# A change to a kernel

A Trainium2 kernel in raw Bass. Each change is traced through the code before it is run; then its result is given, and at the end why.

## The inputs

From the reference program:

~~~python
kernel_name = 'mk_adaln_d1_jaxref_r8_e801e7'
~~~

The reference program's inputs, by name, type and shape:

~~~text
L0_attn_x: float32 [16, 256, 128]
L0_attn_W_qkv: float32 [128, 384]
L0_attn_b_qkv: float32 [384]
L0_attn_W_out: float32 [128, 128]
L0_attn_b_out: float32 [128]
L0_ffn_weight: float32 [128, 128]
L0_ffn_bias: float32 [128]
L0_c: float32 [16, 128]
L0_wmod: float32 [128, 768]
~~~

## The kernel

This version passes the check below. Parts that the changes do not touch are left out, as marked.

~~~python
from contextlib import ExitStack
import concourse.bass as bass
from concourse import mybir
F32 = mybir.dt.float32
F32R = mybir.dt.float32r
FP8 = mybir.dt.float8e4
ALU = mybir.AluOpType
ACT = mybir.ActivationFunctionType
AX_X = mybir.AxisListType.X
P = 128
NB = 16
T = 256
QT = T // P
E = 128
H = 16
D = E // H
BLK = 32
NBLK = QT * E // BLK
FP6_MAX = 7.5
SUB = 64.0
SCALE_FLOOR = 1e-30
LN_EPS = 1e-5
HALF = H // 2
QUAD = 4 * D
ROWS1 = 62
ROWS2 = 64
LEAD = 20
RING = 4
MODB_RING = 4
P1_BANKS = 3
P2_BANKS = 2
FIRST = 2
LAST = NB - 1
HEAD = [8 * (u // 8) + 2 * (u % 4) + (u % 8) // 4 for u in range(16)]
def adaln_block(nc, x, w_qkv, b_qkv, w_out, b_out, w_ffn, b_ffn, cond, w_mod, out):
    mod_rows_dram = nc.dram_tensor("mod_rows_dram", [NB, 4 * E], F32, kind="Internal").ap()
    q_dram = nc.dram_tensor("q_dram", [NB, 2, D, 2, HALF, T], F32, kind="Internal").ap()
    k_dram = nc.dram_tensor("k_dram", [NB, 2, D, 2, HALF, T], F32, kind="Internal").ap()
    with ExitStack() as ctx:
        def sb(name, shape, dt=F32):
            return ctx.enter_context(nc.sbuf_tensor(name, shape, dt))
        def ps(name, shape):
            return ctx.enter_context(nc.psum_tensor(name, shape, F32))
        def sem(name):
            return ctx.enter_context(nc.semaphore(name))
# ... lines 46 to 49 left out
        bqkv_col = sb("bqkv_col", [P, 3])
# ... lines 51 to 53 left out
        bffn_bc = sb("bffn_bc", [P, E])
# ... lines 55 to 70 left out
        wfT = sb("wfT", [P, E])
# ... lines 72 to 84 left out
        qk_full_sb = sb("qk_full_sb", [P, 2, T])
        qk_parts = sb("qk_parts", [P, 2, 2, 2, T], F32R)
        q_rows = sb("q_rows", [P, RING, HALF, T], F32R)
        k_rows = sb("k_rows", [P, RING, HALF, T], F32R)
# ... lines 89 to 99 left out
        modb = sb("modb", [P, MODB_RING, 4, E])
# ... lines 101 to 103 left out
        x1 = sb("x1", [P, QT, E])
# ... lines 105 to 115 left out
        hq = sb("hq", [P, QT, E], FP8)
        hd = sb("hd", [P, QT, E])
        hdT = sb("hdT", [P, T])
        wf_b = sb("wf_b", [P, E])
        bffn_b = sb("bffn_b", [P, E])
        x1b = sb("x1b", [P, QT, E])
        out_sb = sb("out_sb", [P, QT, E])
        ps_p1 = ps("ps_p1", [P, P1_BANKS, 512])
        ps_p2 = ps("ps_p2", [P, P2_BANKS, 512])
        ps_o = ps("ps_o", [P, 512])
        ps_post = ps("ps_post", [P, 512])[:, 0:T]
        ps_pre = ps("ps_pre", [P, 512])[:, 0:T]
        def ffn_psum(b):
            return ps_p1[:, 0, 0:T] if b == LAST - 1 else ps_post
# ... lines 130 to 132 left out
        last_f = [ps_p2[:, t, 0:P] for t in range(QT)]
# ... lines 134 to 168 left out
        q_saved = sem("q_saved")
        k_full = sem("k_full")
        k_saved = sem("k_saved")
        wqk_ready = sem("wqk_ready")
        first_high = sem("first_high")
        first_low = sem("first_low")
        low_ready = sem("low_ready")
        parts_stored = [sem("q_parts_stored"), sem("k_parts_stored")]
        laid_out = [[sem(f"laid_out{i}_{r}") for r in range(2)] for i in range(RING)]
        v_full = sem("v_full")
        v_saved = sem("v_saved")
        p1_full = sem("p1_full")
        max_done = sem("max_done")
        max_high = sem("max_high")
        max_split = sem("max_split")
        maxT_full = sem("maxT_full")
        maxT_saved = sem("maxT_saved")
        max_placed = [sem("max_placed0"), sem("max_placed1")]
        p2_full = sem("p2_full")
# ... lines 188 to 213 left out
        wf_b_ready = sem("wf_b_ready")
        bffn_b_ready = sem("bffn_b_ready")
        x1b_ready = sem("x1b_ready")
# ... lines 217 to 226 left out
        last_x1_ready = sem("last_x1_ready")
# ... lines 228 to 234 left out
        def wait(eng, *needs):
            for s, n in needs:
                if n > 0:
                    eng.wait_ge(s, n)
        def has(b):
            return 0 <= b < NB
        def at1(b, s):
            return divmod(16 * b + s + LEAD, 16)
        def has1(b, s):
            return has(at1(b, s)[0])
        STEPS = range(-2, NB + 3)
        x_tok = x.rearrange("b (p t) e -> p b t e", t=QT)
        out_tok = out.rearrange("b (p t) e -> p b t e", t=QT)
        def x_ready(c):
            return (x_in[c if c < 2 else c // 2 + 1 if c < 6 else 4], 16)
        def in_steps(c):
            return FIRST <= c < NB
        def modb_ready(b):
            return (modb_in[b % MODB_RING], 16 * (b // MODB_RING + 1))
        def centre2(eng, b):
            wait(eng, (rstd2_ready, b + 1))
            for n in range(QT):
                ins = eng.tensor_scalar(xh2[:, n, :], x1[:, n, :], nm2[:, n:n + 1], rstd2[:, n:n + 1],
                                        ALU.add, ALU.mult)
            ins.then_inc(norm2_steps, 1)
        def modulate2(eng, b):
            wait(eng, (norm2_steps, 2 * b + 1))
            eng.tensor_tensor(xm2[:, :, :], xh2[:, :, :],
                              modb[:, b % MODB_RING, 2:3, :].to_broadcast([P, QT, E]), ALU.mult
                              ).then_inc(norm2_steps, 1)
            wait(eng, (norm2_steps, 2 * b + 2))
            eng.tensor_tensor(h2[:, :, :], xm2[:, :, :],
                              modb[:, b % MODB_RING, 1:2, :].to_broadcast([P, QT, E]), ALU.add
                              ).then_inc(h2_ready, 1)
        def quantise(eng, b):
            blocks = lambda t: t[:, :, :].rearrange("p t (k n) -> p (t k) n", n=BLK)
            wait(eng, (scales_ready, b + 1), (hdT_full, b))
            eng.tensor_tensor(blocks(hq), blocks(h2), rs64[:, :].unsqueeze(2).to_broadcast([P, NBLK, BLK]),
                              ALU.mult, saturate=False).then_inc(hq_ready, 1)
            wait(eng, (hq_ready, b + 1))
            eng.tensor_tensor(blocks(hd), blocks(hq), sc64[:, :].unsqueeze(2).to_broadcast([P, NBLK, BLK]),
                              ALU.mult).then_inc(hd_ready, 1)
        def scale_x(eng, c):
            for n in range(QT):
                ins = eng.tensor_scalar(xhat[:, c % 2, n, :], x_all[:, c, n, :], nm1[:, c % 2, n:n + 1],
                                        rstd1[:, c % 2, n:n + 1], ALU.add, ALU.mult)
            ins.then_inc(xhat_ready, 1)
        def store_part(eng, c, kind, parts=range(2)):
            for u in parts:
                eng.dma_start((q_dram, k_dram)[kind][c, :, :, u].rearrange("r d i t -> (r d) i t"),
                              qk_parts[:, c % 2, kind, u, :].bitcast(F32)).then_inc(parts_stored[kind], 16)
        def lay_out(eng, c, kind, halves=range(2)):
            wait(eng, (parts_stored[kind], 32 * (c + 1)), (p2_full, 16 * (c - RING + 1)))
            if c < RING:
                eng.wait_ge(rows_filled[c], 2)
            for r in halves:
                part = (q_dram, k_dram)[kind][c, r].rearrange("d u i t -> d u (i t)")
                if kind == 0:
                    dst = q_rows[64 * r:64 * r + QUAD, c % RING, :, :].rearrange("a i t -> a (i t)")
                    eng.dma_start(dst.bitcast(F32), part.unsqueeze(2).to_broadcast([D, 2, 2, HALF * T])
                                  ).then_inc(laid_out[c % RING][r], 16)
                else:
                    for u in range(2):
                        dst = k_rows[64 * r + u:64 * r + QUAD:2, c % RING, :, :].rearrange("a i t -> a (i t)")
                        eng.dma_start(dst.bitcast(F32), part[:, u:u + 1, :].to_broadcast([D, 2, HALF * T])
                                      ).then_inc(laid_out[c % RING][r], 16)
        block = ctx.enter_context(nc.Block())
        @block.sync
        def _(sp):
# ... lines 304 to 318 left out
            def place_max(b, half):
                wait(sp, (maxT_saved, 2 * b + half + 1))
                for r in range(2):
                    sp.dma_start(q_rows[64 * r + ROWS1:64 * r + ROWS2, b % RING, 4 * half:4 * half + 4, :].bitcast(F32),
                                 maxT[8 * r:8 * r + 8, half, :].bitcast(F32)).then_inc(max_placed[half], 16)
            def load_modb(b):
                was = b - MODB_RING + 1
                wait(sp, (h2_ready, was), (wf_b_ready, was), (bffn_b_ready, was))
                sp.dma_start(modb[:, b % MODB_RING, :, :].rearrange("p a n -> p (a n)"),
                             mod_rows_dram[b:b + 1, :].to_broadcast([P, 4 * E])).then_inc(modb_in[b % MODB_RING], 16)
            def store(b):
                wait(sp, (out_ready, b + 1))
                sp.dma_start(out_tok[:, b:b + 1].rearrange("p a t e -> p (a t) e"), out_sb[:, :, :]
                             ).then_inc(out_stored, 16)
            sp.wait_ge(first_high, 1)
            store_part(sp, 0, 0, (0,))
            sp.wait_ge(first_low, 1)
            store_part(sp, 0, 0, (1,))
            lay_out(sp, 0, 0, (0,))
            lay_out(sp, 0, 1, (0,))
            sp.wait_ge(first_low, 3)
            store_part(sp, 1, 0)
            sp.wait_ge(first_low, 4)
            store_part(sp, 1, 1)
            for r in range(2):
                lay_out(sp, 1, 0, (r,))
                lay_out(sp, 1, 1, (r,))
            sp.dma_start(x_all[:, 4:6, :, :], x_tok[:, 4:6]).then_inc(x_in[3], 16)
            sp.wait_ge(rows_ready, 1)
            sp.dma_start(mod_rows_dram, mod_rows[:, :, :].rearrange("b a n -> b (a n)")).then_inc(rows_stored, 16)
            for b in range(-1, NB + 3):
                c = b + 3
                if b == -1:
# ... lines 352 to 359 left out
                if in_steps(c):
                    sp.wait_ge(low_ready, 2 * (c - FIRST) + 1)
                    store_part(sp, c, 0)
                    sp.wait_ge(low_ready, 2 * (c - FIRST) + 2)
# ... lines 364 to 372 left out
        def _(pool):
# ... lines 374 to 381 left out
            def fill(rows, slot, value):
                pool.memset(rows[:, slot, :, :].bitcast(F32), value).then_inc(rows_filled[slot], 1)
# ... lines 384 to 386 left out
            def split_max(b, half):
                wait(pool, (max_done, 16 * b + 8 * half + 8), (maxT_full, 2 * b + half))
                pool.tensor_copy(max_parts[:, :, :, 0, :], neg_max[:, half, :, :, :]).then_inc(max_high, 1)
                wait(pool, (max_high, 2 * b + half + 1))
                pool.tensor_tensor(max_parts[:, :, :, 1, :], neg_max[:, half, :, :, :],
                                   max_parts[:, :, :, 0, :].bitcast(F32), ALU.subtract).then_inc(max_split, 1)
            def invert_deviation1(c):
                wait(pool, (stats1_ready, c + 1))
                pool.tensor_tensor(rstd1[:, c % 2, :], ve1[:, c % 2, :], minus_half[:, :], ALU.pow
                                   ).then_inc(rstd1_ready, 1)
            def normalise1(c):
                invert_deviation1(c)
                wait(pool, (rstd1_ready, c + 1), (xT_full, c - 1))
                scale_x(pool, c)
            def low_part(c, kind, saved):
                wait(pool, (saved, 2 * (c - FIRST) + 2))
                pool.tensor_tensor(qk_parts[:, c % 2, kind, 1, :], qk_full_sb[:, kind, :],
                                   qk_parts[:, c % 2, kind, 0, :].bitcast(F32), ALU.subtract).then_inc(low_ready, 1)
            def invert_deviation(b):
                wait(pool, (stats2_ready, b + 1))
                pool.tensor_tensor(rstd2[:, :], ve2[:, :], minus_half[:, :], ALU.pow).then_inc(rstd2_ready, 1)
            def ffn_weights(b):
                wait(pool, (f_full, b), (x1b_ready, b))
                pool.tensor_tensor(wf_b[:, :], wfT[:, :], modb[:, b % MODB_RING, 3, :], ALU.mult
                                   ).then_inc(wf_b_ready, 1)
                pool.tensor_tensor(bffn_b[:, :], bffn_bc[:, :], modb[:, b % MODB_RING, 3, :], ALU.mult
                                   ).then_inc(bffn_b_ready, 1)
            def residual2(b):
                wait(pool, (bffn_b_ready, b + 1), (out_ready, b))
                pool.tensor_tensor(x1b[:, :, :], x1[:, :, :], bffn_b[:, :].unsqueeze(1).to_broadcast([P, QT, E]),
                                   ALU.add).then_inc(x1b_ready, 1)
            def attn_weights(b):
                wait(pool, modb_ready(b), (y_full, b - 1))
                pool.tensor_tensor(wout_b[:, b % 2, :], wout_sc[:, :], modb[:, b % MODB_RING, 0, :], ALU.mult
                                   ).then_inc(wout_b_ready, 1)
                pool.tensor_tensor(bias_b[:, :], attn_bias[:, :], modb[:, b % MODB_RING, 0, :], ALU.mult
                                   ).then_inc(bias_b_ready, 1)
                wait(pool, (bias_b_ready, b + 1), x_ready(b), (x1_ready, b - 1))
                pool.tensor_tensor(x_res[:, b % 2, :, :], x_all[:, b, :, :],
                                   bias_b[:, :].unsqueeze(1).to_broadcast([P, QT, E]), ALU.add
                                   ).then_inc(x_res_ready, 1)
            pool.wait_ge(small_ready, 1)
            invert_deviation1(0)
            invert_deviation1(1)
            pool.memset(v_aug[:, :, :, 0:3:2, D:2 * D], 1.0)
            pool.memset(v_aug[:, :, :, 1, :], 0.0).then_inc(pads_ready, 1)
            fill(k_rows, 1, 1.0)
            fill(q_rows, 2, 0.0)
            fill(k_rows, 2, 1.0)
            for b in STEPS:
                c = b + 3
                if b == 0:
                    pool.wait_ge(const_ready, 1)
                if has(b - 2):
                    ffn_weights(b - 2)
                    if b - 2 != LAST:
                        quantise(pool, b - 2)
                    residual2(b - 2)
                if has(b + 1):
                    split_max(b + 1, 0)
                if in_steps(c + 1):
                    normalise1(c + 1)
                if in_steps(c):
                    low_part(c, 0, q_saved)
                    low_part(c, 1, k_saved)
                if has(b):
                    attn_weights(b)
                if has(b + 1):
                    split_max(b + 1, 1)
                if has(b - 1):
                    invert_deviation(b - 1)
# ... lines 458 to 461 left out
        def _(act):
            def fill(rows, slot, scale, bias):
                act.activation(rows[:, slot, :, :], ident[:, 0:1].to_broadcast([P, HALF * T]).rearrange(
                    "p (i t) -> p i t", i=HALF), ACT.Copy, scale=scale, bias=bias).then_inc(rows_filled[slot], 1)
            act.dma_start(x_all[:, 0:1, :, :], x_tok[:, 0:1]).then_inc(x_in[0], 16)
            act.wait_ge(c_full, 1)
# ... lines 468 to 476 left out
            def save_hT(c):
                wait(act, (xT_full, c + 1), (v_full, c - 2))
                act.activation(hT[:, c % 3, :], ps_pre[:, :], ACT.Identity, scale=scaleT[:, c:c + 1],
                               bias=shiftT[:, c:c + 1]).then_inc(hT_saved, 1)
            def first_qk(c, kind, full):
                wait(act, (full, c + 1))
                act.activation(qk_parts[:, c % 2, kind, 0, :], ps_p2[:, kind, 0:T], ACT.Identity,
                               bias=bqkv_col[:, kind:kind + 1]).then_inc(first_high, 1)
            def save_qk(c, kind, full, saved):
                wait(act, (full, c + 1), (low_ready, 2 * (c - FIRST - 1) + kind + 1),
                     (parts_stored[kind], 32 * (c - 1)))
                bias = bqkv_col[:, kind:kind + 1]
                act.activation(qk_full_sb[:, kind, :], ps_pre[:, :], ACT.Identity, bias=bias).then_inc(saved, 1)
                act.activation(qk_parts[:, c % 2, kind, 0, :], ps_pre[:, :], ACT.Identity, bias=bias
                               ).then_inc(saved, 1)
            def save_v(b):
                wait(act, (v_full, b + 1), (pv_done, 4 * (b - 1)))
                act.activation(v_aug[:, b % 2, :, 0:3:2, 0:D],
                               ps_pre[:, :].rearrange("p (n r d) -> p n r d", r=2, d=D), ACT.Copy
                               ).then_inc(v_saved, 1)
            def save_maxT(b, half):
                wait(act, (maxT_full, 2 * b + half + 1), (max_placed[half], 32 * b))
                act.activation(maxT[:, half, :], ps_pre[0:16, 0:T], ACT.Copy).then_inc(maxT_saved, 1)
            def exponentials(b, u):
                v = u // 4
                needs = [(p2_full, 16 * b + u + 1)]
                if u % 4 == 0:
                    needs.append((pv_done, 4 * b + v - 1))
                wait(act, *needs)
                act.activation(probs[:, v % 2, u % 4, :], ps_p2[:, (16 * b + u) % P2_BANKS, :], ACT.Exp).then_inc(exp_done, 1)
            def save_last(t, full, dst, src, saved, *before):
                wait(act, (full, t + 1), *before)
                act.activation(dst, src, ACT.Copy).then_inc(saved, 1)
            def save(b, full, reader, dst, src, saved, per=1):
                wait(act, (full, per * (b + 1)), (reader, b))
                act.activation(dst, src, ACT.Copy).then_inc(saved, 1)
            save_hT(0)
            act.wait_ge(bias_loaded, 16 * 3)
# ... lines 515 to 517 left out
            store_part(act, 0, 1, (0,))
            save_hT(1)
            act.wait_ge(first_low, 2)
            store_part(act, 0, 1, (1,))
            first_qk(1, 0, q_full)
            first_qk(1, 1, k_full)
            lay_out(act, 0, 0, (1,))
            lay_out(act, 0, 1, (1,))
            save_v(0)
            fill(q_rows, 3, 0.0, 0.0)
            fill(k_rows, 3, 0.0, 1.0)
            for b in STEPS:
                c = b + 3
                for s in range(16):
                    if has(b):
                        exponentials(b, s)
                    if s == 1 and b - 1 == LAST:
# ... lines 535 to 543 left out
                        save_qk(c, 0, q_full, q_saved)
                    if s == 5 and b - 1 == LAST:
                        for t in range(QT):
                            save_last(t, last_onT_full, onT[:, t * P:(t + 1) * P], last_turned[t], last_onT_saved,
                                      (y_full, LAST))
                        save(b - 2, hdT_full, f_full, hdT[:, :], ffn_psum(b - 2), hdT_saved)
                    elif s == 5 and has(b - 1):
                        save(b - 1, onT_full, y_full, onT[:, :], ps_post[:, :], onT_saved)
                    if s == 5 and in_steps(c):
                        save_qk(c, 1, k_full, k_saved)
                    if s == 7 and has(b + 1):
                        save_maxT(b + 1, 0)
                    if s == 9 and has(b + 1) and b >= 0:
                        save_v(b + 1)
                    if s == 13 and b - 2 == LAST:
                        for t in range(QT):
                            save_last(t, last_hdT_full, hdT[:, t * P:(t + 1) * P], last_turned[t], last_hdT_saved,
                                      (f_full, LAST))
                    elif s == 13 and has(b - 2) and b - 2 != LAST - 1:
# ... lines 563 to 566 left out
        def _(dve):
            done = [0]
            def step(ins):
                done[0] += 1
                ins.then_inc(dve_setup, 1)
                return done[0]
            dve.memset(q_rows[:, 0, :, :].bitcast(F32), 0.0).then_inc(rows_filled[0], 1)
            dve.wait_ge(small_ready, 1)
            def finish_stats(mv, nm, ve, aggregated, value):
                wait(dve, (aggregated, value))
                dve.tensor_tensor(nm[:, :], mv[:, :, 0], minus_one[:, :], ALU.mult)
                return dve.tensor_tensor(ve[:, :], mv[:, :, 1], eps[:, :], ALU.add)
            def stats1(c):
                wait(dve, x_ready(c))
                for n in range(QT):
                    ins = dve.bn_stats(st1[:, n, :], x_all[:, c, n, :])
                ins.then_inc(st1_done, 1)
            def aggregate1(c):
                wait(dve, (st1_done, c + 1), (xhat_ready, c - 1))
                for n in range(QT):
                    ins = dve.bn_aggr(mv1[:, n, :], st1[:, n, :])
                ins.then_inc(aggregated1, 1)
                finish_stats(mv1, nm1[:, c % 2], ve1[:, c % 2], aggregated1, c + 1).then_inc(stats1_ready, 1)
            def first_low_part(c, kind):
                wait(dve, (first_high, 2 * c + kind + 1))
                dve.scalar_tensor_tensor(qk_parts[:, c % 2, kind, 1, :], ps_p2[:, kind, 0:T],
                                         bqkv_col[:, kind:kind + 1], qk_parts[:, c % 2, kind, 0, :].bitcast(F32),
                                         ALU.add, ALU.subtract).then_inc(first_low, 1)
            def scale_first(c):
                wait(dve, (rstd1_ready, c + 1))
                for n in range(QT):
                    ins = dve.scalar_tensor_tensor(xhat[:, c % 2, n, :], x_all[:, c, n, :], nm1[:, c % 2, n:n + 1],
                                                   rstd1[:, c % 2, n:n + 1].to_broadcast([P, E]), ALU.add, ALU.mult)
                ins.then_inc(xhat_ready, 1)
            dve.wait_ge(cexp_ready, 1)
            n = step(dve.tensor_scalar(c_den[:, :], c_exp[:, :], 1.0, None, ALU.add))
            stats1(0)
            dve.wait_ge(dve_setup, n)
            n = step(dve.reciprocal(c_sig[:, :], c_den[:, :]))
            aggregate1(0)
            dve.wait_ge(dve_setup, n)
            dve.tensor_tensor(cT[:, :], ps_pre[:, 0:NB], c_sig[:, :], ALU.mult).then_inc(cT_ready, 1)
            scale_first(0)
            dve.wait_ge(mod_full, 1)
            dve.tensor_copy(shiftT[:, :], ps_post[:, 0:NB])
            dve.tensor_scalar(scaleT[:, :], ps_post[:, NB:2 * NB], 1.0, None, ALU.add).then_inc(modT_ready, 1)
            stats1(1)
            aggregate1(1)
# ... lines 615 to 654 left out
            def maxima(b, s):
                half, r, j = s // HALF, s % HALF // 4, s % 4
                needs = [(p1_full, 16 * b + s + 1)]
                if s % HALF == 0:
                    needs.append((max_split, 2 * (b - 1) + half + 1))
                wait(dve, *needs)
                dve.tensor_reduce(neg_max[:, half, :, r, j],
                                  ps_p1[:, (16 * b + s) % P1_BANKS, :].rearrange("p (q k) -> p q k", q=QT), AX_X,
                                  ALU.max, negate=True).then_inc(max_done, 1)
            def heads_out(t):
                return t.rearrange("p (t h c) -> p t h c", t=QT, c=2 * D)
            def invert(b):
                wait(dve, (o_full, b + 1))
                dve.reciprocal(inv_den[:, :, :], heads_out(ps_o[:, :])[:, :, :, D]).then_inc(den_ready, 1)
            def normalise(b):
                wait(dve, (den_ready, b + 1), (onT_full, b))
                dve.tensor_tensor(o_norm[:, :, :].rearrange("p t (h d) -> p (t h) d", d=D),
                                  ps_o[:, :].rearrange("p (n c) -> p n c", c=2 * D)[:, :, 0:D],
                                  inv_den[:, :, :].rearrange("p t h -> p (t h)").unsqueeze(2)
                                  .to_broadcast([P, QT * H, D]), ALU.mult).then_inc(o_ready, 1)
            def residual1(b):
                wait(dve, (y_full, b + 1), (x_res_ready, b + 1), (x1b_ready, b))
                dve.tensor_tensor(x1[:, :, :], ps_post[:, :].rearrange("p (t e) -> p t e", t=QT),
                                  x_res[:, b % 2, :, :], ALU.add).then_inc(x1_ready, 1)
                wait(dve, (x1_ready, b + 1))
                for n in range(QT):
                    ins = dve.bn_stats(st2[:, n, :], x1[:, n, :])
                ins.then_inc(st2_done, 1)
            def stats2(b):
                wait(dve, (st2_done, b + 1))
                for n in range(QT):
                    ins = dve.bn_aggr(mv2[:, n, :], st2[:, n, :])
                ins.then_inc(aggregated2, 1)
                finish_stats(mv2, nm2, ve2, aggregated2, b + 1).then_inc(stats2_ready, 1)
            def block_max(b):
                wait(dve, (h2_ready, b + 1), (hd_ready, b))
                dve.tensor_reduce(amax[:, :], h2[:, :, :].rearrange("p t (k n) -> p (t k) n", n=BLK), AX_X, ALU.max,
                                  apply_absolute_value=True).then_inc(amax_ready, 1)
            def block_scale(b):
                wait(dve, (amax_ready, b + 1))
                dve.scalar_tensor_tensor(sc64[:, :], amax[:, :], SUB / FP6_MAX, floor64[:, :], ALU.mult, ALU.max
                                         ).then_inc(sc_ready, 1)
            def block_inverse(b):
                wait(dve, (sc_ready, b + 1))
                dve.reciprocal(rs64[:, :], sc64[:, :]).then_inc(scales_ready, 1)
            def finish(b):
                wait(dve, (f_full, b + 1), (x1b_ready, b + 1), (out_stored, 16 * b))
                dve.tensor_tensor(out_sb[:, :, :], ffn_psum(b).rearrange("p (t e) -> p t e", t=QT),
                                  x1b[:, :, :], ALU.add).then_inc(out_ready, 1)
            def normalise_last(t):
                heads = last_o[t].rearrange("p (h c) -> p h c", c=2 * D)
                wait(dve, (last_o_full, t + 1))
                dve.reciprocal(inv_den[:, t, :], heads[:, :, D]).then_inc(last_den_ready, 1)
                wait(dve, (last_den_ready, t + 1), (onT_full, LAST))
                dve.tensor_tensor(o_norm[:, t, :].rearrange("p (h d) -> p h d", d=D), heads[:, :, 0:D],
                                  inv_den[:, t, :].unsqueeze(2).to_broadcast([P, H, D]), ALU.mult
                                  ).then_inc(last_o_ready, 1)
            def residual_last(t):
                wait(dve, (last_y_full, t + 1), (x_res_ready, NB), (x1b_ready, LAST))
                dve.tensor_tensor(x1[:, t, :], last_y[t], x_res[:, LAST % 2, t, :], ALU.add).then_inc(last_x1_ready, 1)
                wait(dve, (last_x1_ready, t + 1))
                dve.bn_stats(st2[:, t, :], x1[:, t, :]).then_inc(st2_done, 1)
            def stats2_last():
                wait(dve, (st2_done, LAST + QT))
                for n in range(QT):
                    ins = dve.bn_aggr(mv2[:, n, :], st2[:, n, :])
                ins.then_inc(aggregated2, 1)
                finish_stats(mv2, nm2, ve2, aggregated2, NB).then_inc(stats2_ready, 1)
            def modulate_last():
                wait(dve, (rstd2_ready, NB), modb_ready(LAST))
                for n in range(QT):
                    dve.scalar_tensor_tensor(xm2[:, n, :], x1[:, n, :], nm2[:, n:n + 1],
                                             modb[:, LAST % MODB_RING, 2, :], ALU.add, ALU.mult
                                             ).then_inc(last_scaled, 1)
                for n in range(QT):
                    wait(dve, (last_scaled, n + 1))
                    dve.scalar_tensor_tensor(h2[:, n, :], xm2[:, n, :], rstd2[:, n:n + 1],
                                             modb[:, LAST % MODB_RING, 1, :], ALU.mult, ALU.add
                                             ).then_inc(last_h2_ready, 1)
            def block_scales_last():
                wait(dve, (last_h2_ready, QT), (hd_ready, LAST))
                dve.tensor_reduce(amax[:, :], h2[:, :, :].rearrange("p t (k n) -> p (t k) n", n=BLK), AX_X, ALU.max,
                                  apply_absolute_value=True).then_inc(amax_ready, 1)
                block_scale(LAST)
                block_inverse(LAST)
            def quantise_last():
                blocks = lambda w, t: w[:, t, :].rearrange("p (k n) -> p k n", n=BLK)
                of = lambda w, t: w[:, t * (NBLK // QT):(t + 1) * (NBLK // QT)].unsqueeze(2).to_broadcast(
                    [P, NBLK // QT, BLK])
                wait(dve, (scales_ready, NB), (hdT_full, LAST))
                for t in range(QT):
                    dve.tensor_tensor(blocks(hq, t), blocks(h2, t), of(rs64, t), ALU.mult, saturate=False
                                      ).then_inc(last_hq_ready, 1)
                for t in range(QT):
                    wait(dve, (last_hq_ready, t + 1))
                    dve.tensor_tensor(blocks(hd, t), blocks(hq, t), of(sc64, t), ALU.mult).then_inc(last_hd_ready, 1)
            def finish_last(t):
                wait(dve, (last_f_full, t + 1), (x1b_ready, NB), (out_stored, 16 * LAST))
                ins = dve.tensor_tensor(out_sb[:, t, :], last_f[t], x1b[:, t, :], ALU.add)
                if t == QT - 1:
                    ins.then_inc(out_ready, 1)
            for b in STEPS:
                for s in range(16):
                    if has1(b, s):
                        maxima(*at1(b, s))
# ... lines 760 to 780 left out
                        aggregate1(b + 5)
                    if s == 9 and b - 1 == LAST:
                        for t in range(QT):
                            residual_last(t)
                        stats2_last()
                        finish(b - 2)
                        modulate_last()
                    elif s == 9 and has(b - 1):
                        residual1(b - 1)
                    if s == 10 and has(b - 1) and b - 1 != LAST:
                        stats2(b - 1)
        @block.tensor
        def _(pe):
            pe.wait_ge(ident_ready, 1)
            pe.wait_ge(c_loaded, 16)
            pe.transpose(ps_pre[:, 0:NB], c_sb[:, :], ident[0:NB, 0:NB]).then_inc(c_full, 1)
            pe.wait_ge(cT_ready, 1)
            pe.wait_ge(wmod_loaded, 16)
# ... lines 799 to 802 left out
            def before_scores1(b, s):
                wait(pe, (max_done, 16 * b + s + 1 - P1_BANKS))
                if s == 0 or s == 4:
                    wait(pe, (laid_out[b % RING][s // 4], 48 * (b // RING + 1)))
            def scores1(b, s, t):
                h = HEAD[s]
                r, i, slot = h % 2, h // 2, b % RING
                ins = pe.matmul(ps_p1[:, (16 * b + s) % P1_BANKS, t * T:(t + 1) * T],
                                q_rows[64 * r:64 * r + ROWS1, slot, i, t * P:(t + 1) * P],
                                k_rows[64 * r:64 * r + ROWS1, slot, i, :], start=True, stop=True)
                if t == QT - 1:
                    ins.then_inc(p1_full, 1)
            def before_scores2(b, u):
                wait(pe, (exp_done, 16 * b + u + 1 - P2_BANKS))
                if u % HALF == 0:
                    wait(pe, (max_placed[u // HALF], 32 * (b + 1)))
            def scores2(b, u, t):
                h = HEAD[u]
                r, i, slot = h % 2, h // 2, b % RING
                ins = pe.matmul(ps_p2[:, (16 * b + u) % P2_BANKS, t * T:(t + 1) * T],
                                k_rows[64 * r:64 * r + ROWS2, slot, i, t * P:(t + 1) * P],
                                q_rows[64 * r:64 * r + ROWS2, slot, i, :], start=True, stop=True)
                if t == QT - 1:
                    ins.then_inc(p2_full, 1)
            def values(b, v, tiles=range(QT)):
                half, r = v // 2, v % 2
                wait(pe, (exp_done, 16 * b + 4 * v + 4))
                if v == 0:
                    wait(pe, (v_saved, b + 1), (o_ready, b))
                for t in tiles:
                    for j in range(4):
                        at = v_aug[:, b % 2, t * (H // 2) + 4 * half + j, :, :].rearrange("p c d -> p (c d)")
                        ins = pe.matmul(ps_o[32 * j:32 * j + 32, half * T:(half + 1) * T],
                                        at[:, 2 * D * r:2 * D * r + 32], probs[:, v % 2, j, t * T:(t + 1) * T],
                                        start=(r == 0 and t == 0), stop=(r == 1 and t == QT - 1))
                if t == QT - 1:
                    ins.then_inc(pv_done, 1)
            def transpose_x(c, *before):
                wait(pe, (xhat_ready, c + 1), *before)
                for n in range(QT):
                    ins = pe.transpose(ps_pre[:, n * P:(n + 1) * P], xhat[:, c % 2, n, :], ident[:, :])
                ins.then_inc(xT_full, 1)
            def project_v(c, *before):
                wait(pe, (hT_saved, c + 1), *before)
                for t in range(QT):
                    ins = pe.matmul(ps_pre[:, t * P:(t + 1) * P], hT[:, c % 3, t * P:(t + 1) * P],
                                    wqkv_sb[:, 2 * E:3 * E], start=True, stop=True)
                ins.then_inc(v_full, 1)
            def project_qk(c, kind, full, dst, *before):
                wait(pe, (hT_saved, c + 1), *before)
                pe.matmul(dst, wqk_sb[:, kind, :], hT[:, c % 3, :], start=True, stop=True
                          ).then_inc(full, 1)
            def transpose_max(b, half, *before):
                wait(pe, (max_split, 2 * b + half + 1), *before)
                for t in range(QT):
                    ins = pe.matmul(ps_pre[0:2 * HALF, t * P:(t + 1) * P],
                                    max_parts[:, t, :, :, :].rearrange("p r a j -> p (r a j)"), ident_r[:, :],
                                    start=True, stop=True)
                ins.then_inc(maxT_full, 1)
            def transpose_o(b):
                wait(pe, (oT_saved, b + 1))
                for t in range(QT):
                    for half in range(2):
                        ins = pe.transpose(ps_o[:, t * T + half * P:t * T + (half + 1) * P],
                                           oT[:, half * T + t * P:half * T + (t + 1) * P], ident[:, :])
                ins.then_inc(o_full, 1)
            def transpose_norm(b):
                wait(pe, (o_ready, b + 1), (out_ready, b - 1))
                for t in range(QT):
                    ins = pe.transpose(ps_post[:, t * P:(t + 1) * P], o_norm[:, t, :], ident[:, :])
                ins.then_inc(onT_full, 1)
            def project_out(b):
                wait(pe, (onT_saved, b + 1), (wout_b_ready, b + 1))
                for t in range(QT):
                    ins = pe.matmul(ps_post[:, t * P:(t + 1) * P], onT[:, t * P:(t + 1) * P], wout_b[:, b % 2, :],
                                    start=True, stop=True)
                ins.then_inc(y_full, 1)
            def transpose_hd(b):
                wait(pe, (hd_ready, b + 1), (max_done, 16 * NB) if b == LAST - 1 else (x1_ready, b + 2))
                for t in range(QT):
                    ins = pe.transpose(ffn_psum(b)[:, t * P:(t + 1) * P], hd[:, t, :], ident[:, :])
                ins.then_inc(hdT_full, 1)
            def linear(b):
                wait(pe, (hdT_saved, b + 1), (wf_b_ready, b + 1))
                for t in range(QT):
                    ins = pe.matmul(ffn_psum(b)[:, t * P:(t + 1) * P], hdT[:, t * P:(t + 1) * P], wf_b[:, :],
                                    start=True, stop=True)
                ins.then_inc(f_full, 1)
            def transpose_o_last(t):
                wait(pe, (last_oT_saved, t + 1), (exp_done, 16 * NB))
                for half in range(2):
                    ins = pe.transpose(last_o[t][:, half * P:(half + 1) * P],
                                       oT[:, half * T + t * P:half * T + (t + 1) * P], ident[:, :])
                ins.then_inc(last_o_full, 1)
            def transpose_norm_last(t):
                wait(pe, (last_o_ready, t + 1), (max_done, 16 * NB))
                pe.transpose(last_turned[t], o_norm[:, t, :], ident[:, :]).then_inc(last_onT_full, 1)
            def project_out_last(t):
                wait(pe, (last_onT_saved, t + 1), (wout_b_ready, NB),
                     (maxT_saved, 2 * NB) if t == 0 else (out_ready, LAST - 1))
                pe.matmul(last_y[t], onT[:, t * P:(t + 1) * P], wout_b[:, LAST % 2, :], start=True, stop=True
                          ).then_inc(last_y_full, 1)
            def transpose_hd_last(t):
                wait(pe, (last_hd_ready, t + 1))
                pe.transpose(last_turned[t], hd[:, t, :], ident[:, :]).then_inc(last_hdT_full, 1)
            def linear_last(t):
                wait(pe, (last_hdT_saved, t + 1), (wf_b_ready, NB))
                pe.matmul(last_f[t], hdT[:, t * P:(t + 1) * P], wf_b[:, :], start=True, stop=True
                          ).then_inc(last_f_full, 1)
            transpose_x(0)
            pe.wait_ge(wqk_ready, 1)
            project_qk(0, 0, q_full, ps_p2[:, 0, 0:T])
            project_qk(0, 1, k_full, ps_p2[:, 1, 0:T])
            transpose_x(1, (hT_saved, 1))
            project_qk(1, 0, q_full, ps_p2[:, 0, 0:T], (first_low, 1))
            project_qk(1, 1, k_full, ps_p2[:, 1, 0:T], (first_low, 2))
            pe.wait_ge(wmod_rows_loaded, 16)
            pe.matmul(ps_o[0:NB, :], cT[:, :], wmod_sb[:, 2 * E:6 * E], start=True, stop=True).then_inc(rows_full, 1)
            pe.wait_ge(bv_ready, 1)
            pe.wait_ge(wfd_ready, 1)
            pe.transpose(ps_post[:, 0:E], wf_d[:, :], ident[:, :])
            pe.matmul(ps_post[:, E:2 * E], bv_bc[:, :], wout_sc[:, :], start=True, stop=True).then_inc(const_full, 1)
            project_v(0, (hT_saved, 2))
            for b in STEPS:
# ... lines 927 to 934 left out
                for s in range(0, 16, 2):
# ... lines 936 to 952 left out
                            transpose_o_last(t)
                    elif s == 2 and has(b - 1):
                        transpose_o(b - 1)
                    if s == 2 and pre:
                        project_qk(c, 0, q_full, ps_pre[:, :])
                    if s == 4 and pre:
                        project_qk(c, 1, k_full, ps_pre[:, :], (q_saved, 2 * (c - FIRST + 1)))
                    if s == 4 and b - 1 == LAST:
                        for t in range(QT):
                            transpose_norm_last(t)
                        transpose_hd(b - 2)
                    elif s == 4 and has(b - 1):
                        transpose_norm(b - 1)
                    if s == 6 and has(b):
                        values(b, 0)
                    if s == 6 and has(b + 1):
                        transpose_max(b + 1, 0, (k_saved, 2 * (c - FIRST + 1)) if pre else (maxT_saved, 2 * (b + 1)))
                    if s == 8 and b - 1 == LAST:
                        for t in range(QT):
                            project_out_last(t)
                        linear(b - 2)
                    elif s == 8 and has(b - 1):
                        project_out(b - 1)
# ... lines 976 to 993 left out
_INS = ['L0_attn_x', 'L0_attn_W_qkv', 'L0_attn_b_qkv', 'L0_attn_W_out', 'L0_attn_b_out', 'L0_ffn_weight',
        'L0_ffn_bias', 'L0_c', 'L0_wmod']
_OUTS = [((16, 256, 128), 'float32')]
def kernel(**inputs):
# ... lines 998 to 1003 left out
    for name in _INS:
        a = _np.ascontiguousarray(inputs[name])
        arrays[f"in_{name}_dram"] = a
        args.append(nc.dram_tensor(f"in_{name}_dram", a.shape, _mybir.dt.from_np(a.dtype), kind="ExternalInput").ap())
    for i, (shape, dtype) in enumerate(_OUTS):
        dt = _mybir.dt.from_np(_np.dtype(dtype))
        args.append(nc.dram_tensor(f"out_{i}_dram", shape, dt, kind="ExternalOutput").ap())
# ... lines 1011 to 1015 left out
~~~

## The check

Each version is built for the chip and then run in the instruction-level simulator with its race detector on. The run must end, and the outputs must be finite and agree with the reference within bounds. A version can fail by a data race, a semaphore race, a deadlock, NaN or inf, wrong values, a read of memory that it has not written, or a refusal by the build. The simulator fills memory that was never written with NaN and refuses most reads of bytes that still belong to an earlier tile. The race detector takes semaphore waits and drains, with what follows from them, as order. Queue order serves between TensorE's matmuls and transposes, except in the row-tile case below; on another engine it does not order a compute instruction's write after an earlier compute instruction's read, whatever the distance. It also counts as data races, when nothing orders them, two engines on one PSUM bank and 32-partition quadrant, reads included; two matmuls from different row tiles of one tiling mode into one bank and quadrant; and two Pool instructions in which different Q7 cores both read or both write the same 16 partitions, the cores being counted from each operand's start partition. A wait on an engine's compute instruction covers its earlier compute instructions. Most reads of SBUF or PSUM bytes last written under another tensor's name are refused, padding included.

## Change 1, to the kernel above

~~~diff
--- before.py
+++ after.py
@@ -119,6 +119,9 @@
         wf_b = sb("wf_b", [P, E])
         bffn_b = sb("bffn_b", [P, E])
         x1b = sb("x1b", [P, QT, E])
+        last_wf = sb("last_wf", [P, E])
+        last_bffn = sb("last_bffn", [P, E])
+        last_x1b = sb("last_x1b", [P, QT, E])
         out_sb = sb("out_sb", [P, QT, E])
         ps_p1 = ps("ps_p1", [P, P1_BANKS, 512])
         ps_p2 = ps("ps_p2", [P, P2_BANKS, 512])
@@ -172,6 +175,7 @@
         wqk_ready = sem("wqk_ready")
         first_high = sem("first_high")
         first_low = sem("first_low")
+        high_ready = sem("high_ready")
         low_ready = sem("low_ready")
         parts_stored = [sem("q_parts_stored"), sem("k_parts_stored")]
         laid_out = [[sem(f"laid_out{i}_{r}") for r in range(2)] for i in range(RING)]
@@ -334,15 +338,10 @@
             store_part(sp, 0, 0, (0,))
             sp.wait_ge(first_low, 1)
             store_part(sp, 0, 0, (1,))
-            lay_out(sp, 0, 0, (0,))
-            lay_out(sp, 0, 1, (0,))
-            sp.wait_ge(first_low, 3)
-            store_part(sp, 1, 0)
-            sp.wait_ge(first_low, 4)
-            store_part(sp, 1, 1)
-            for r in range(2):
-                lay_out(sp, 1, 0, (r,))
-                lay_out(sp, 1, 1, (r,))
+            for c in range(FIRST):
+                for r in range(2):
+                    lay_out(sp, c, 0, (r,))
+                    lay_out(sp, c, 1, (r,))
             sp.dma_start(x_all[:, 4:6, :, :], x_tok[:, 4:6]).then_inc(x_in[3], 16)
             sp.wait_ge(rows_ready, 1)
             sp.dma_start(mod_rows_dram, mod_rows[:, :, :].rearrange("b a n -> b (a n)")).then_inc(rows_stored, 16)
@@ -398,8 +397,11 @@
                 invert_deviation1(c)
                 wait(pool, (rstd1_ready, c + 1), (xT_full, c - 1))
                 scale_x(pool, c)
-            def low_part(c, kind, saved):
-                wait(pool, (saved, 2 * (c - FIRST) + 2))
+            def split_part(c, kind, saved):
+                n = 2 * (c - FIRST) + kind + 1
+                wait(pool, (saved, c - FIRST + 1), (parts_stored[kind], 32 * (c - 1)))
+                pool.tensor_copy(qk_parts[:, c % 2, kind, 0, :], qk_full_sb[:, kind, :]).then_inc(high_ready, 1)
+                wait(pool, (high_ready, n))
                 pool.tensor_tensor(qk_parts[:, c % 2, kind, 1, :], qk_full_sb[:, kind, :],
                                    qk_parts[:, c % 2, kind, 0, :].bitcast(F32), ALU.subtract).then_inc(low_ready, 1)
             def invert_deviation(b):
@@ -411,6 +413,10 @@
                                    ).then_inc(wf_b_ready, 1)
                 pool.tensor_tensor(bffn_b[:, :], bffn_bc[:, :], modb[:, b % MODB_RING, 3, :], ALU.mult
                                    ).then_inc(bffn_b_ready, 1)
+            def ffn_weights_last():
+                gate = modb[:, LAST % MODB_RING, 3, :]
+                pool.tensor_tensor(last_wf[:, :], wfT[:, :], gate, ALU.mult).then_inc(wf_b_ready, 1)
+                pool.tensor_tensor(last_bffn[:, :], bffn_bc[:, :], gate, ALU.mult).then_inc(bffn_b_ready, 1)
             def residual2(b):
                 wait(pool, (bffn_b_ready, b + 1), (out_ready, b))
                 pool.tensor_tensor(x1b[:, :, :], x1[:, :, :], bffn_b[:, :].unsqueeze(1).to_broadcast([P, QT, E]),
@@ -428,27 +434,26 @@
             pool.wait_ge(small_ready, 1)
             invert_deviation1(0)
             invert_deviation1(1)
+            fill(k_rows, 1, 1.0)
             pool.memset(v_aug[:, :, :, 0:3:2, D:2 * D], 1.0)
             pool.memset(v_aug[:, :, :, 1, :], 0.0).then_inc(pads_ready, 1)
-            fill(k_rows, 1, 1.0)
-            fill(q_rows, 2, 0.0)
-            fill(k_rows, 2, 1.0)
             for b in STEPS:
                 c = b + 3
                 if b == 0:
                     pool.wait_ge(const_ready, 1)
-                if has(b - 2):
+                if has(b - 2) and b - 2 != LAST:
                     ffn_weights(b - 2)
-                    if b - 2 != LAST:
-                        quantise(pool, b - 2)
+                    quantise(pool, b - 2)
                     residual2(b - 2)
+                if b - 1 == LAST:
+                    ffn_weights_last()
                 if has(b + 1):
                     split_max(b + 1, 0)
                 if in_steps(c + 1):
                     normalise1(c + 1)
                 if in_steps(c):
-                    low_part(c, 0, q_saved)
-                    low_part(c, 1, k_saved)
+                    split_part(c, 0, q_saved)
+                    split_part(c, 1, k_saved)
                 if has(b):
                     attn_weights(b)
                 if has(b + 1):
@@ -483,11 +488,8 @@
                 act.activation(qk_parts[:, c % 2, kind, 0, :], ps_p2[:, kind, 0:T], ACT.Identity,
                                bias=bqkv_col[:, kind:kind + 1]).then_inc(first_high, 1)
             def save_qk(c, kind, full, saved):
-                wait(act, (full, c + 1), (low_ready, 2 * (c - FIRST - 1) + kind + 1),
-                     (parts_stored[kind], 32 * (c - 1)))
-                bias = bqkv_col[:, kind:kind + 1]
-                act.activation(qk_full_sb[:, kind, :], ps_pre[:, :], ACT.Identity, bias=bias).then_inc(saved, 1)
-                act.activation(qk_parts[:, c % 2, kind, 0, :], ps_pre[:, :], ACT.Identity, bias=bias
+                wait(act, (full, c + 1), (low_ready, 2 * (c - FIRST - 1) + kind + 1))
+                act.activation(qk_full_sb[:, kind, :], ps_pre[:, :], ACT.Identity, bias=bqkv_col[:, kind:kind + 1]
                                ).then_inc(saved, 1)
             def save_v(b):
                 wait(act, (v_full, b + 1), (pv_done, 4 * (b - 1)))
@@ -521,11 +523,13 @@
             store_part(act, 0, 1, (1,))
             first_qk(1, 0, q_full)
             first_qk(1, 1, k_full)
-            lay_out(act, 0, 0, (1,))
-            lay_out(act, 0, 1, (1,))
+            act.wait_ge(first_low, 3)
+            store_part(act, 1, 0)
             save_v(0)
-            fill(q_rows, 3, 0.0, 0.0)
-            fill(k_rows, 3, 0.0, 1.0)
+            act.wait_ge(first_low, 4)
+            store_part(act, 1, 1)
+            fill(q_rows, 2, 0.0, 0.0)
+            fill(k_rows, 2, 0.0, 1.0)
             for b in STEPS:
                 c = b + 3
                 for s in range(16):
@@ -547,12 +551,15 @@
                             save_last(t, last_onT_full, onT[:, t * P:(t + 1) * P], last_turned[t], last_onT_saved,
                                       (y_full, LAST))
                         save(b - 2, hdT_full, f_full, hdT[:, :], ffn_psum(b - 2), hdT_saved)
-                    elif s == 5 and has(b - 1):
+                    elif s == (5 if in_steps(c) else 7) and has(b - 1):
                         save(b - 1, onT_full, y_full, onT[:, :], ps_post[:, :], onT_saved)
                     if s == 5 and in_steps(c):
                         save_qk(c, 1, k_full, k_saved)
                     if s == 7 and has(b + 1):
                         save_maxT(b + 1, 0)
+                    if s == 11 and b == -1:
+                        fill(q_rows, 3, 0.0, 0.0)
+                        fill(k_rows, 3, 0.0, 1.0)
                     if s == 9 and has(b + 1) and b >= 0:
                         save_v(b + 1)
                     if s == 13 and b - 2 == LAST:
@@ -598,9 +605,9 @@
                     ins = dve.scalar_tensor_tensor(xhat[:, c % 2, n, :], x_all[:, c, n, :], nm1[:, c % 2, n:n + 1],
                                                    rstd1[:, c % 2, n:n + 1].to_broadcast([P, E]), ALU.add, ALU.mult)
                 ins.then_inc(xhat_ready, 1)
+            stats1(0)
             dve.wait_ge(cexp_ready, 1)
             n = step(dve.tensor_scalar(c_den[:, :], c_exp[:, :], 1.0, None, ALU.add))
-            stats1(0)
             dve.wait_ge(dve_setup, n)
             n = step(dve.reciprocal(c_sig[:, :], c_den[:, :]))
             aggregate1(0)
@@ -720,6 +727,10 @@
                     ins = dve.bn_aggr(mv2[:, n, :], st2[:, n, :])
                 ins.then_inc(aggregated2, 1)
                 finish_stats(mv2, nm2, ve2, aggregated2, NB).then_inc(stats2_ready, 1)
+            def residual2_last():
+                wait(dve, (bffn_b_ready, NB), (last_x1_ready, QT))
+                dve.tensor_tensor(last_x1b[:, :, :], x1[:, :, :], last_bffn[:, :].unsqueeze(1).to_broadcast([P, QT, E]),
+                                  ALU.add).then_inc(x1b_ready, 1)
             def modulate_last():
                 wait(dve, (rstd2_ready, NB), modb_ready(LAST))
                 for n in range(QT):
@@ -750,7 +761,7 @@
                     dve.tensor_tensor(blocks(hd, t), blocks(hq, t), of(sc64, t), ALU.mult).then_inc(last_hd_ready, 1)
             def finish_last(t):
                 wait(dve, (last_f_full, t + 1), (x1b_ready, NB), (out_stored, 16 * LAST))
-                ins = dve.tensor_tensor(out_sb[:, t, :], last_f[t], x1b[:, t, :], ALU.add)
+                ins = dve.tensor_tensor(out_sb[:, t, :], last_f[t], last_x1b[:, t, :], ALU.add)
                 if t == QT - 1:
                     ins.then_inc(out_ready, 1)
             for b in STEPS:
@@ -784,6 +795,7 @@
                             residual_last(t)
                         stats2_last()
                         finish(b - 2)
+                        residual2_last()
                         modulate_last()
                     elif s == 9 and has(b - 1):
                         residual1(b - 1)
@@ -907,7 +919,7 @@
                 pe.transpose(last_turned[t], hd[:, t, :], ident[:, :]).then_inc(last_hdT_full, 1)
             def linear_last(t):
                 wait(pe, (last_hdT_saved, t + 1), (wf_b_ready, NB))
-                pe.matmul(last_f[t], hdT[:, t * P:(t + 1) * P], wf_b[:, :], start=True, stop=True
+                pe.matmul(last_f[t], hdT[:, t * P:(t + 1) * P], last_wf[:, :], start=True, stop=True
                           ).then_inc(last_f_full, 1)
             transpose_x(0)
             pe.wait_ge(wqk_ready, 1)
@@ -956,17 +968,17 @@
                     if s == 2 and pre:
                         project_qk(c, 0, q_full, ps_pre[:, :])
                     if s == 4 and pre:
-                        project_qk(c, 1, k_full, ps_pre[:, :], (q_saved, 2 * (c - FIRST + 1)))
+                        project_qk(c, 1, k_full, ps_pre[:, :], (q_saved, c - FIRST + 1))
                     if s == 4 and b - 1 == LAST:
                         for t in range(QT):
                             transpose_norm_last(t)
                         transpose_hd(b - 2)
-                    elif s == 4 and has(b - 1):
+                    elif s == (4 if pre else 6) and has(b - 1):
                         transpose_norm(b - 1)
                     if s == 6 and has(b):
                         values(b, 0)
                     if s == 6 and has(b + 1):
-                        transpose_max(b + 1, 0, (k_saved, 2 * (c - FIRST + 1)) if pre else (maxT_saved, 2 * (b + 1)))
+                        transpose_max(b + 1, 0, (k_saved, c - FIRST + 1) if pre else (maxT_saved, 2 * (b + 1)))
                     if s == 8 and b - 1 == LAST:
                         for t in range(QT):
                             project_out_last(t)
~~~

### Trace

1. Hunks in order.
- `last_wf`, `last_bffn`, `last_x1b`: new SBUF tensors of 512 + 512 + 1024 bytes per partition.
- `high_ready`: new semaphore.
- Sync prologue: the `first_low` 3 and 4 waits and both `store_part(sp, 1, ...)` go; all of `lay_out` for c = 0, 1 is now on this queue.
- Pool: `low_part` becomes `split_part`, which writes both halves of `qk_parts`; `ffn_weights_last` is added; the fills of slot 2 go.
- Act: `save_qk` writes only `qk_full_sb`; `store_part(act, 1, 0)` and `(act, 1, 1)` are added; the fills of slots 2 and 3 move; the `onT` save is at s = 5 or 7.
- Vector: `stats1(0)` moves; `residual2_last` is added; `finish_last` reads `last_x1b`.
- Tensor: `linear_last` reads `last_wf`; the `q_saved`/`k_saved` counts halve; `transpose_norm` is at s = 4 or 6.

2. New tensors. `last_wf` and `last_bffn` are written by `ffn_weights_last` at b = 16, from `wfT`, `bffn_bc` and `modb` slot 15 % 4 = 3. The slot's load was awaited by Pool in `attn_weights(15)` through `modb_ready(15)`. `linear_last` waits `(wf_b_ready, NB)`: `ffn_weights(14)` at b = 16 makes 15, the last one makes 16. `last_x1b` is written by `residual2_last` after `(bffn_b_ready, NB)` and `(last_x1_ready, QT)`, and `finish_last` waits `(x1b_ready, NB)`. The writers precede the readers by those waits. Growth is 2 KiB per partition; a full total cannot be formed from the printed lines.

3. Does `x1b_ready` keep its order with two producers? `residual2(14)` on Pool makes 15. `residual_last` on Vector waits `(x1b_ready, LAST)` = 15 before writing `x1`, and `residual2_last` follows on that engine after `(last_x1_ready, 2)`. The sixteenth increment follows the fifteenth.

4. `split_part`. For c = 2: waits `saved` 1 and `parts_stored[kind]` 32, writes high, `high_ready` becomes 1 (kind 0) or 2 (kind 1), then `low_ready` the same. For c = 9, kind 1: n = 16, `saved` 8, stored 256. For c = 15, kind 1: n = 28, `saved` 14. `save_qk` rewrites `qk_full_sb` only after the previous `low_ready`, and the previous subtract is that increment's instruction. The subtract waits `(high_ready, n)`, so its read of the high half is fresh. SBUF operands on Pool are legal. The halved counts `(q_saved, c - FIRST + 1)` match one increment per `save_qk`. These counts close.

5. Fills. Slot 2 now gets two Act increments before the step loop, slot 3 two at b = -1, s = 11; `lay_out` asks for 2. Sync handles c = 3 at b = 0, so the slot 3 fills precede that need in Act's program. Slot 1 keeps its Pool fill of `k_rows`; its other fill lies in left-out lines. The counts agree.

6. Prologue stores. Question: can `lay_out(sp, 0, 0)` still tell which stores raised `parts_stored[0]`? Its wait is `(parts_stored[kind], 32 * (c + 1))`, thus 32 for c = 0. Increments of 16 each come from `store_part(sp, 0, 0, (0,))`, `store_part(sp, 0, 0, (1,))`, and, from Act, the two DMAs of `store_part(act, 1, 0)`.

7. Formerly sync issued the c = 1 stores after `lay_out(sp, 0, 0, (0,))` and `lay_out(sp, 0, 1, (0,))` had waited for 32 on both semaphores, so no c = 1 increment could exist before those waits passed. Now Act issues them after only `act.wait_ge(first_low, 3)`. That value comes from Vector's `first_low_part(1, 0)`, which waits `first_high` 3, from Act's `first_qk(1, 0, q_full)`. The tensor side waits `(first_low, 1)` and `(first_low, 2)`. None of these waits for a store to land. `qk_parts[:, 1]` is another slot than c = 0, so no buffer hazard supplies the order either.

8. With real numbers: the first c = 0 store gives 16, one of the c = 1 stores gives 32, and the wait passes while `qk_parts[:, 0, 0, 1]` may still be on its way to `q_dram[0]`. The Trainium skill's DMA page says that DMAs in flight on one semaphore may satisfy a count through the later one's partial completions, and that issuing engines share the DMA engines without completion order. Hence c = 1 increments are unordered with sync's wait for 32, and different increments can meet it.

9. `parts_stored[1]` has the same form: Act issues two c = 0 stores, then `act.wait_ge(first_low, 4)` and the two c = 1 stores, with no printed wait on `parts_stored[1]` between them. `save_v(0)` waits `v_full` 1 from `project_v(0)`, which rests on `hT_saved` and constants in the printed lines. Sync's `lay_out(sp, 0, 1)` waits for 32 against four unordered contributions. Act's lines 515 to 517 come before these stores and cannot await the c = 0 u = 1 store, issued after them. Sync's own wait must therefore be ordered by something else, and no printed line does it.

10. Tensor schedule. `elif s == (4 if pre else 6) and has(b - 1)` follows `if s == 4 and b - 1 == LAST`. At b = 16 the last branch runs at s = 4. At s = 6 that `if` is false, and with `pre` false for c = 19 (its definition is left out) and `has(15)` true, `transpose_norm(15)` is issued. It waits `(o_ready, 16)`. Only `normalise` raises `o_ready`; the last block uses `normalise_last` and `last_o_ready`.

11. Could a left-out call of `normalise(15)` raise it? It would need `den_ready` 16, from `invert(15)`, which waits `(o_full, 16)`. `transpose_o(15)` sits behind an `elif` at the same s = 2 as the special branch, so the printed lines give `o_full` only 15. Act repeats the slip: at b = 16, s = 7, `save(15, onT_full, ...)` waits `onT_full` 16. The tensor queue stops before `project_out_last`, so the run cannot end. This is a second fault, in the tail.

12. Vector's moved `stats1(0)` waits `x_ready(0)` and has no link with `c_den`; `dve_setup` values are unchanged. That hunk closes.

13. Two faults stand. The tail hang would occur at b = 16, but the unordered increments on `parts_stored` occur in the prologue, and the missing order holds on any schedule. The detector should meet that first: `lay_out(sp, 0, 0)` waits for 32 while c = 1 stores from Act can supply it. The forecast is a semaphore race, with the hang as the next likely outcome.

Verdict before the run: it fails with a semaphore race (chance of passing: 2 in 100).

### Result

The version failed with a semaphore race.

~~~text
SemaphoreRace: Activation (I-1380) increments semaphore 153:q_parts_stored from 32 to 48 and is not ordered after SP (I-69)'s wait for it >= 32, which can be met by SP (I-65) (incremented it to 16), SP (I-67) (incremented it to 32) and also by SP (I-67) (incremented it to 32) and this update: on hardware the wait may pass after either.
~~~

## Trying a fix

Steps 6 to 9 found it: I-1380 is Act's c = 1 store, raising `q_parts_stored` 32 to 48; SP's I-69 waits for 32. Act must await 32 on `parts_stored[0]`, likewise `parts_stored[1]`, before storing. Steps 10 and 11's tail calls need `b - 1 != LAST`.

~~~diff
--- before.py
+++ after.py
@@ -524,8 +524,8 @@
             first_qk(1, 0, q_full)
             first_qk(1, 1, k_full)
-            act.wait_ge(first_low, 3)
+            wait(act, (first_low, 3), (parts_stored[0], 32))
             store_part(act, 1, 0)
             save_v(0)
-            act.wait_ge(first_low, 4)
+            wait(act, (first_low, 4), (parts_stored[1], 32))
             store_part(act, 1, 1)
             fill(q_rows, 2, 0.0, 0.0)
@@ -552,5 +552,5 @@
                                       (y_full, LAST))
                         save(b - 2, hdT_full, f_full, hdT[:, :], ffn_psum(b - 2), hdT_saved)
-                    elif s == (5 if in_steps(c) else 7) and has(b - 1):
+                    elif s == (5 if in_steps(c) else 7) and has(b - 1) and b - 1 != LAST:
                         save(b - 1, onT_full, y_full, onT[:, :], ps_post[:, :], onT_saved)
                     if s == 5 and in_steps(c):
@@ -974,5 +974,5 @@
                             transpose_norm_last(t)
                         transpose_hd(b - 2)
-                    elif s == (4 if pre else 6) and has(b - 1):
+                    elif s == (4 if pre else 6) and has(b - 1) and b - 1 != LAST:
                         transpose_norm(b - 1)
                     if s == 6 and has(b):
~~~

Act's c = 1 increments now follow the two increments that each wait for 32 counts, which is enough even without following SP's wait. The c = 0 stores need nothing later from Act, so no cycle forms. The tail no longer asks for `o_ready` 16 or `onT_full` 16. No count or space total changes. The remaining risk lies in the left-out lines and in the later `transpose_norm` at blocks 13 to 15, which looks ordered. Chance of passing: 86 in 100.

The patched version passed the check.

The run confirms that `wait(act, (first_low, 3), (parts_stored[0], 32))` and its k twin end the race; no chip ran the patched version. The patch cures the fault, but Act can no longer issue the c = 1 stores of a kind while the c = 0 stores of that kind are in flight. No run tested the tail hunks alone. The forecast's "`transpose_norm` at blocks 13 to 15" names loop values of b (`pre` is left out, so likely): the call takes b - 1, blocks 12 to 14.

## Why change 1 failed

The message rests on this rule: an update that could help meet a wait must be ordered after that wait, or after the increments that the wait counts. Before the change SP issued the c = 1 stores itself, behind its own `lay_out` waits for 32.

A chip could be harmed (not run): the Trainium skill's DMA page reports a wait passing early on two DMAs that share a semaphore, so `lay_out` could read `q_dram[0]` half stored.

The trace in hindsight. The forecast was right. Steps 6 to 8 decided it: four increments of 16 against a wait for 32, with no wait ordering Act's after SP's. Step 4 is false where it says "These counts close": at c = 2 `split_part` waits for 32 on `parts_stored`, which by the printed lines a c = 1 increment can help make, the same fault in a second wait that the message does not name. In the patched version that wait is still for 32, but Act issues the c = 1 stores only once the c = 0 stores have made it.

Step 9's k pair is not named by the message; it is likely the same, and no run showed it alone. Step 7 on `first_low` and step 11 on `transpose_o` lean on left-out lines.

The second fault of steps 10 and 11, `transpose_norm(15)` waiting for `o_ready` 16, was never seen in a run; the patched version does not have it, since both branches gain `b - 1 != LAST`. The rule there is that a general branch moved to another step is no longer excluded by the special branch it was an `elif` of.

To carry over. When DMA stores move to another queue while sharing a completion semaphore, check for each wait that every increment it does not count is ordered after that wait, or after the increments it counts. Stores that all the waits count together may be in flight together. Recheck every waiter, including those that guard buffer reuse.
